# A change to a kernel

A Trainium2 kernel in raw Bass. Each change is traced through the code before it is run; then its result is given, and at the end why.

## The inputs

From the reference program:

~~~python
kernel_name = 'mk_gnn_resnorm_d4_gnn_r64_0ad9c0'
~~~

The reference program's inputs, by name, type and shape:

~~~text
x: float32 [50000, 96]
src: int32 [25000]
dst: int32 [25000]
edge_attr_17: float32 [25000, 17]
edge_attr_32: float32 [25000, 32]
L0_gnn_W1_msg: float32 [96, 96]
L0_gnn_W1_edge: float32 [32, 96]
L0_gnn_W1_root: float32 [96, 96]
L0_gnn_b1: float32 [96]
L0_gnn_W2_msg: float32 [96, 96]
L0_gnn_W2_edge: float32 [32, 96]
L0_gnn_W2_root: float32 [96, 96]
L0_gnn_b2: float32 [96]
L2_gnn_weight: float32 [96, 96]
L2_gnn_bias: float32 [96]
L3_gnn_W1: float32 [96, 17]
L3_gnn_b1: float32 [96]
L3_gnn_W2: float32 [96, 96]
L3_gnn_b2: float32 [96]
L3_gnn_Ws: float32 [96, 96]
L3_gnn_bs: float32 [96]
L3_gnn_Wn: float32 [96, 96]
L3_gnn_bn: float32 [96]
~~~

## The kernel

This version passes the check below. Parts that the changes do not touch are left out, as marked.

~~~python
import numpy as np
import concourse.bass as bass
from concourse import mybir
from concourse.alu_op_type import AluOpType as ALU
from contextlib import ExitStack
F32 = mybir.dt.float32
BF16 = mybir.dt.bfloat16
I32 = mybir.dt.int32
F16 = mybir.dt.float16
U8 = mybir.dt.uint8
ACT = mybir.ActivationFunctionType
AX_X = mybir.AxisListType.X
N, E, D, DE32, DE17 = 50000, 25000, 96, 32, 17
P = 128
TILES = -(-E // P)
EP = TILES * P
CH = 4
CW = CH * P
CHUNKS = TILES // CH
GR = 4
RMAX = -(-CHUNKS // GR)
RW = GR * CW
TX = RMAX * GR * CH
EX = TX * P
TC = TX + 2 * CH
# ... lines 26 to 33 left out
J = 10
BN = P * J
BLOCKS = N // BN
REST = N - BLOCKS * BN
NEG = -3.0e38
# ... lines 39 to 44 stand in the diff
    for c in range(peel * unroll):
        body(c // unroll, c % unroll)
    with eng.Fori(peel, rounds) as r:
        for u in range(unroll):
# ... lines 49 to 51 left out
class Phase:
    def __init__(self, nc, name):
        self.nc, self.name, self.ctx, self.sems = nc, name, ExitStack(), []
    def __enter__(self):
        return self
    def sb(self, name, shape, dt=F32):
        return self.ctx.enter_context(self.nc.sbuf_tensor(f"{self.name}_{name}", shape, dt))
    def ps(self, name, shape, dt=F32):
        return self.ctx.enter_context(self.nc.psum_tensor(f"{self.name}_{name}", shape, dt))
    def sem(self, name):
        s = self.ctx.enter_context(self.nc.semaphore(f"{self.name}_{name}"))
# ... lines 63 to 71 left out
def held(eng, tick):
    eng.sem_inc(tick, 1)
def build(nc, a, out):
    dram = {}
    def scratch(name, shape, dt=F32):
        dram[name] = nc.dram_tensor(f"scr_{name}", shape, dt, kind="Internal").ap()
# ... lines 78 to 81 left out
    agga = scratch("agga", (N, D))
    sorted1, sorted2 = scratch("sorted1", (EP, 2), I32), scratch("sorted2", (EP, 2), I32)
    odeg, ideg, adeg, alast = (scratch(k, (NT,)) for k in ("odeg", "ideg", "adeg", "alast"))
    aggd, aggs = scratch("aggd", (N, D)), scratch("aggs", (N, D))
    c1, x1, x2, x3, fn = (scratch(k, (N, D)) for k in ("c1", "x1", "x2", "x3", "fn"))
    t1 = scratch("t1", (N, T1W))
    sums = [scratch("sums0", (EX, D)), scratch("sums1", (EX, D))]
    keep = ExitStack()
    def sb(name, shape, dt=F32):
        return keep.enter_context(nc.sbuf_tensor(name, shape, dt))
    with keep:
# ... lines 93 to 106 left out
        k1, v1 = sb("k1", [P, TILES], I32), sb("v1", [P, TC], I32)
# ... lines 108 to 112 left out
        w_h = sb("w_h", [P, D])
        w_2 = sb("w_2", [D + 1, D])
        w_s = sb("w_s", [D + 1, D])
        w_n = sb("w_n", [D, D])
        bias_gcn = sb("bias_gcn", [P, D])
        eps = sb("eps", [P, 1])
        zero = sb("zero", [P, J * D])
# ... lines 120 to 137 stand in the diff
            brow = ph.sb("brow", [1, 3, D])
            sF, dF, prv, nxt = (ph.sb(k, [P, TILES], I32) for k in ("sF", "dF", "prv", "nxt"))
            fl = ph.sb("fl", [P, TILES])
            lf = ph.sb("lf", [P, TILES])
# ... lines 142 to 144 left out
            s_c, s_v, s_ld, s_e, s_t, s_cp, s_st = (ph.sem(k) for k in (
                "iota", "dve", "weights_in", "edges_in", "turned", "copied", "stored"))
            full, tail = (P - 1) * TILES, E - (P - 1) * TILES
            with nc.Block() as block:
# ... lines 149 to 158 left out
                def _(dve):
                    nc.vector.memset(zero[:, :], 0.0)
# ... lines 161 to 222 left out
                def _(act):
# ... lines 224 to 232 left out
                    act.dma_start(wt[:, 1, :], a["L3_gnn_Ws"]).then_inc(s_ld, 16)
                    act.dma_start(wt[:, 2, :], a["L3_gnn_Wn"]).then_inc(s_ld, 16)
                    act.dma_start(w_2[D:D + 1, :], row(a["L3_gnn_b2"])).then_inc(s_ld, 16)
                    act.dma_start(brow[:, 0, :], row(a["L3_gnn_bs"])).then_inc(s_ld, 16)
# ... lines 237 to 243 stand in the diff
                raw, rawf = ph.sb("raw", [HALF, 2, P * words], I32), ph.sb("rawf", [HALF, 2, P * words])
                pt = ph.ps("pt", [P, 2 * words, P])
                s_in, s_f, s_t, s_o = (ph.sem(k) for k in ("rows_in", "as_float", "turned", "cols"))
                with nc.Block() as block:
# ... lines 248 to 270 left out
        def digits(keys, high, dig, digi, inact, link):
            if high:
                nc.vector.tensor_scalar(inact[:, :], keys[:, 0:TILES], INACTIVE.bit_length() - 1, None, ALU.arith_shift_right)
                link(nc.vector.tensor_scalar(digi[:, :], keys[:, 0:TILES], INACTIVE - 1, NB.bit_length() - 1,
# ... lines 275 to 277 left out
            else:
                link(nc.vector.tensor_scalar(digi[:, :], keys[:, 0:TILES], NB - 1, None, ALU.bitwise_and))
                link(nc.vector.tensor_copy(dig[:, :], digi[:, :]))
        class Histogram:
            def __init__(self, ph, cols, table, last_table=None, found=None, source=None, tiles=None):
                self.tiles = tiles
                self.cols, self.table, self.last_table, self.found, self.source = cols, table, last_table, found, source
                self.lo, self.hi = ph.sb("lo", [P, TILES]), ph.sb("hi", [P, TILES])
                self.loi, self.hii = ph.sb("loi", [P, TILES], I32), ph.sb("hii", [P, TILES], I32)
                self.ohl = [ph.sb(f"ohl{v}", [P, CH, NB], BF16) for v in range(2)]
                self.hw = NB2 if tiles == "high" else 2 * NH
                self.ohh = [ph.sb(f"ohh{v}", [P, CH, self.hw], BF16) for v in range(2)]
                if tiles is not None:
                    self.classes = ph.sb("classes", [P, TILES], I32)
                    self.per_tile = [ph.ps("tile", [P, 2, NB])] if tiles == "low" else [ph.ps(f"tile{h}", [P, 512]) for h in range(2)]
                self.hist = ph.sb("hist", [NH, 2, NB])
                self.acc = ph.ps("acc", [P, 2, NB])
                self.s_digits, self.s_oh, self.s_mm, self.s_h, self.s_stored = (
                    ph.sem(k) for k in ("digits", "onehots", "added", "hist", "hist_stored"))
                if last_table is not None:
                    self.run, self.ones_row = ph.sb("run", [NH, 2, NB]), ph.sb("ones_row", [NH, NB])
                    self.off, self.total = ph.sb("off", [NH, 2]), ph.sb("total", [1, 2], I32)
                    self.po, self.po2, self.po3 = (ph.ps(k, [P, 512]) for k in ("po", "po2", "po3"))
                    self.s_run, self.s_off, self.s_tot = (ph.sem(k) for k in ("run", "offsets", "totals"))
                if found is not None:
                    self.srct, self.has = ph.sb("srct", [NH, 2, NB]), ph.sb("has", [NH, 2, NB], BF16)
                    self.pth = ph.ps("pth", [NH, 2, CH, P], BF16)
                    self.oht = [ph.sb(f"oht{v}", [NH, 2, CH, P], BF16) for v in range(2)]
                    self.pf = ph.ps("pf", [P, CH, NB])
                    self.junk, self.hit = ph.sb("junk", [P, NB]), ph.sb("hit", [P, CH])
                    self.s_src, self.s_has, self.s_ot, self.s_oc, self.s_lk, self.s_ttr, self.s_hit = (
                        ph.sem(k) for k in ("source_in", "has", "onehots_turned", "onehots_copied", "looked_up",
                                            "reduced", "hits"))
            def dve_before(self, dve):
# ... lines 312 to 317 left out
                if self.tiles == "high":
# ... lines 319 to 328 left out
            def look(self, dve, c, v):
                dve.wait_ge(self.s_lk, c + 1)
                for j in range(CH):
                    if not (isinstance(c, int) and c == 0 and j == 0):
# ... lines 333 to 337 left out
                nc.vector.tensor_copy(self.found[:, bass.ds(c * CH, CH)], self.hit[:, :]).then_inc(self.s_hit, 1)
# ... lines 339 to 350 left out
            def dve_after(self, dve):
# ... lines 352 to 354 left out
                dve.wait_ge(self.s_mm, CHUNKS)
                if self.tiles == "low":
                    nc.vector.tensor_copy(cnt[:, :, 0:NB], self.per_tile[0][0:HALF, :, :])
                elif self.tiles == "high":
# ... lines 359 to 388 left out
            def pe_lookup(self, pe, c, v):
                if isinstance(c, int) and c == 0:
                    pe.wait_ge(self.s_has, 1)
                pe.wait_ge(self.s_oc, c + 1)
                if not (isinstance(c, int) and c == 0):
# ... lines 394 to 399 left out
            def pe_step(self, pe, c, v):
                static = isinstance(c, int)
# ... lines 402 to 410 left out
                for j in range(CH):
                    for h in range(2):
                        last = nc.tensor.matmul(self.acc[0:NH, h, :], self.ohh[v][:, j, h * NH:(h + 1) * NH],
                                                self.ohl[v][:, j, :], start=static and c == 0 and j == 0 and h == 0,
                                                stop=static and c == CHUNKS - 1 and j == CH - 1 and h == 1)
                if self.tiles is not None:
                    for j in range(CH):
                        low = self.tiles == "low"
                        to = self.per_tile[0][0:HALF, j % 2, :] if low else self.per_tile[j % 2][0:HALF, 0:NB2]
                        last = nc.tensor.matmul(to, window[:, bass.ds(HALF - 1 - (2 * c + j // 2), HALF)],
                                                (self.ohl if low else self.ohh)[v][:, j, :],
                                                start=static and c == 0 and j < (1 if low else 2),
                                                stop=static and c == CHUNKS - 1 and j >= (3 if low else 2))
# ... lines 424 to 426 left out
            def pe_after(self, pe):
                if self.found is not None:
                    self.pe_lookup(pe, CHUNKS - 1, (CHUNKS - 1) % 2)
# ... lines 430 to 439 left out
            def act_step(self, act, c, v):
# ... lines 441 to 443 left out
                if not (isinstance(c, int) and c < 2):
# ... lines 445 to 458 left out
        def histogram(name, cols, table, last_table, tiles):
            with Phase(nc, name) as ph:
                h = Histogram(ph, cols, table, last_table, tiles=tiles)
                with nc.Block() as block:
                    @block.vector
                    def _(dve):
                        h.dve_before(dve)
                        sweep(dve, CHUNKS, 2, lambda r, u: h.dve_step(dve, 2 * r + u, u))
                        h.dve_after(dve)
                    @block.tensor
                    def _(pe):
                        sweep(pe, CHUNKS, 2, lambda r, u: h.pe_step(pe, 2 * r + u, u))
                        h.pe_after(pe)
                    @block.sync
                    def _(sp):
                        h.sp_after(sp)
# ... lines 475 to 481 stand in the diff
            LB = 2 if mode == "edge" else 1
            NG = 2 if mode == "first" else 1
            GIN = 64 * NG
            dyn = rounds_of is not None
            with Phase(nc, name) as ph:
                g = [ph.sb(f"g{u}", [P, CH, 2 * D if mode == "first" else P]) for u in range(GR)]
# ... lines 488 to 490 left out
                rows = [ph.sb(f"rows{u}", [P, CH, D]) for u in range(2)]
# ... lines 492 to 494 left out
                side = Histogram(ph, *counted) if counted is not None else None
                NP = 1 if side is not None and side.found is not None else 2
# ... lines 497 to 501 left out
                s_g = [ph.sem(f"gathered{u}") for u in range(GR)]
                s_at = [ph.sem(f"attr_in{u}") for u in range(GR)]
                s_out = [ph.sem(f"out{u}") for u in range(2)]
                s_ready, s_slot, s_f, s_turn, s_te, s_mm, s_scan, s_back, s_rows, s_tick, s_one = (
                    ph.sem(k) for k in ("buffers_ready", "slots", "formed", "turned", "turned_copied", "product",
                                        "scanned", "back", "rows", "tick", "ones_row"))
                s_hid, s_relu, s_w, s_msg, s_half, s_half2 = (
                    ph.sem(k) for k in ("hidden", "relu", "edge_weight", "message", "first_term", "second_term"))
                gw = T1W if mode == "init" else D
                def count(eng):
                    if not dyn:
                        return None, 0
                    n = eng.value_load(rounds_of, min_val=0, max_val=RMAX - 2) + 2
                    o = 0 if first_round_of is None else eng.value_load(first_round_of, min_val=0, max_val=RMAX - 2)
                    return n, o
                def chunks(eng, n, body, tail=1):
                    if n is None:
                        sweep(eng, CHUNKS, GR, body, tail=tail)
# ... lines 520 to 522 left out
                    with eng.Fori(1, n) as r:
                        for u in range(GR):
                            body(r, u)
                def trail(n, k, body):
                    for i in range(k, 0, -1):
                        body(*(divmod(CHUNKS - i, GR) if n is None else (n - 1, GR - i)))
                def behind(r, u, k):
                    return r + (u - k) // GR, (u - k) % GR
                def known(c, least):
                    return isinstance(c, int) and c < least
                with nc.Block() as block:
                    @block.gpsimd
                    def _(pool):
                        n, o = count(pool)
                        def put(r, u):
                            c = GR * r + u
                            pool.wait_ge(s_rows, c + 1)
                            if zeroed is not None and known(c, 1):
                                pool.wait_ge(s_z, zeroed)
                            held(pool, s_tick)
                            for j in range(CH):
                                nc.gpsimd.indirect_dma_start(
                                    target[:, :], bass.IndirectOffsetOnAxis(ap=sslot[u % 2][:, j:j + 1], axis=0),
                                    rows[u % 2][:, j, :], None, bounds_check=N - 1, oob_is_err=False
                                    ).then_inc(s_out[u % 2], 16)
                        def step(r, u):
# ... lines 549 to 555 left out
                            for k, t in enumerate([table, table2][:NG]):
                                for j in range(CH):
                                    nc.gpsimd.indirect_dma_start(
                                        g[u][:, j, k * D:k * D + gw], None, t[:, :],
                                        bass.IndirectOffsetOnAxis(ap=gslot[u][:, k, j:j + 1], axis=0)
# ... lines 561 to 570 left out
                        for u in range(GR):
                            pool.wait_ge(s_g[u], GIN * (-(-(CHUNKS - u) // GR) if n is None else n))
                        if scatter:
                            for u in range(2):
                                pool.wait_ge(s_out[u], 64 * (-(-(CHUNKS - u) // 2) if n is None else 2 * n))
                        held(pool, s_tick)
                    @block.sync
                    def _(sp):
                        n, o = count(sp)
                        if side is not None:
                            side.sp_before(sp)
                        if attr is not None:
                            def load(r, u):
# ... lines 584 to 588 left out
                                if isinstance(c, int) and c == CHUNKS - 1:
# ... lines 590 to 593 left out
                                                 ).then_inc(s_at[u], 16)
                                    sp.dma_start(g[u][0:left - nt * P, nt, D:D + de], attr[c * CW + nt * P:E, :]
                                                 ).then_inc(s_at[u], 16)
                                else:
# ... lines 598 to 603 stand in the diff
                                c = GR * r + u
                                sp.wait_ge(s_rows, c + 1)
                                sp.dma_start(wr[bass.ds(c * CW, CW), :].rearrange("(j p) d -> p j d", p=P),
                                             rows[u % 2][:, :, :]).then_inc(s_out[u % 2], 16)
# ... lines 608 to 611 left out
                        if side is not None:
                            side.sp_after(sp)
                    @block.scalar
                    def _(act):
                        n, o = count(act)
                        def src_of(c):
                            return c * CH if isinstance(o, int) else nc.s_assert_within(
                                c * CH + o * (GR * CH), 0, TC - CH,
                                skip_runtime_bounds_check_because="rounds and first round add up to RMAX")
                        def slot(r, u):
# ... lines 622 to 624 left out
                            if mode == "first":
                                nc.scalar.copy(gslot[u][:, 1, :], gidx2[:, bass.ds(src_of(c), CH)])
                            nc.scalar.copy(gslot[u][:, 0, :], gidx[:, bass.ds(src_of(c), CH)]).then_inc(s_slot, 1)
                        def evict(r, u):
# ... lines 629 to 633 left out
                            if scatter:
                                nc.scalar.copy(sslot[v][:, :], sidx[:, bass.ds(src_of(c), CH)])
                            nc.scalar.copy(rows[v][:, :, :], pr[v % NP][:, 0:CH * D].rearrange("p (j d) -> p j d", d=D)
                                           ).then_inc(s_rows, 1)
                        def step(r, u):
                            c = GR * r + u
                            v = u % 2
                            if n is not None or not (isinstance(c, int) and c >= CHUNKS - 2):
                                slot(*behind(r, u, -2))
                            if mode == "init":
                                act.wait_ge(s_g[u], GIN * (r + 1))
                                nc.scalar.copy(hh[:, bass.ds(c * CH, CH), :], g[u][:, :, 0:D])
                                for k, col in enumerate(cols):
                                    last = nc.scalar.copy(col[:, bass.ds(c * CH, CH)], g[u][:, :, D + k])
# ... lines 648 to 663 left out
                            if side is not None:
                                side.act_step(act, c, v)
# ... lines 666 to 670 left out
                    def _(pe):
# ... lines 672 to 691 left out
                        def step(r, u):
# ... lines 693 to 725 left out
                            if side is not None:
                                side.pe_step(pe, c, v)
                        chunks(pe, n, step)
                        if mode == "edge":
                            back(*divmod(CHUNKS - 2, GR))
                            edge_weight(*divmod(CHUNKS - 1, GR))
                            back(*divmod(CHUNKS - 1, GR))
                        else:
                            trail(n, LB, back)
                        if side is not None:
                            side.pe_after(pe)
                    @block.vector
                    def _(dve):
# ... lines 739 to 741 left out
                        if side is not None:
                            side.dve_before(dve)
                        def form(r, u):
# ... lines 745 to 749 left out
                            tile_ = lambda j: bass.ds(c * CH + j, 1)
                            h_ = lambda j: hh[:, tile_(j), :].rearrange("p o d -> p (o d)")
                            if mode == "first":
# ... lines 753 to 762 left out
                                nc.vector.tensor_tensor(hh[:, bass.ds(c * CH, CH), :], hh[:, bass.ds(c * CH, CH), :],
                                                        g[u][:, :, D:2 * D], ALU.add)
                            for j in range(CH):
                                last = nc.vector.scalar_tensor_tensor(
                                    f[v][:, j, :], g[u][:, j, 0:D], cols[1][:, tile_(j)],
                                    f[v][:, j, :] if mode == "first" else h_(j), ALU.mult, ALU.add)
# ... lines 769 to 777 left out
                        def scan(r, u):
# ... lines 779 to 796 left out
                            at_edge = c * CW if isinstance(o, int) else nc.s_assert_within(
                                c * CW + o * RW, 0, EX - CW,
                                skip_runtime_bounds_check_because="rounds and first round add up to RMAX")
                            nc.vector.tensor_tensor_scan(
                                sc[v][:, :], flags[:, bass.ds(at_edge, CW)], data,
# ... lines 802 to 809 left out
                        def counted_scan(r, u):
                            side.dve_step(dve, GR * r + u, u % 2)
                            scan(r, u)
                        chunks(dve, n, step if formed else scan if side is None else counted_scan)
                        if formed:
                            trail(n, 1, scan)
# ... lines 816 to 828 stand in the diff
                self.ri, self.rpart = (ph.sb(k, [HALF, nb], I32) for k in ("ri", "rpart"))
                self.rhi, self.rlo = ([ph.sb(f"{k}{h}", [HALF, nb], BF16) for h in range(2)] for k in ("rhi", "rlo"))
                self.posf = [ph.sb(f"posf{v}", [P, CH]) for v in range(GR)]
                self.pos = [ph.sb(f"pos{v}", [P, CH], I32) for v in range(GR)]
                self.pay = [ph.sb(f"pay{v}", [P, CH, 2], I32) for v in range(GR)]
                self.pp = [ph.ps(f"pp{i}", [P, 2, 512]) for i in range(2)]
                self.s_link, self.s_pre, self.s_base, self.s_oh, self.s_pos, self.s_red, self.s_rank, self.s_pay, \
                    self.s_tick = (ph.sem(k) for k in ("base_chain", "prefixes", "bases", "onehots", "positions",
                                                       "reduced", "ranked", "payload", "tick"))
                self.s_sc = [ph.sem(f"scattered{v}") for v in range(GR)]
            def dve_before(self, dve):
                nb, acc = self.nb, self.pp[0]
# ... lines 841 to 847 left out
                digits(self.keys, self.high, self.dig, self.digi, self.inact, link)
                link(nc.vector.tensor_copy(self.cntf[:, :], cnt[:, 0, 0:nb]))
                dve.wait_ge(self.s_pre, 1)
                link(nc.vector.tensor_copy(self.tot[:, :], acc[0:HALF, 1, 0:nb]))
                link(nc.vector.tensor_tensor_scan(self.base[:, 1:nb + 1], self.ones_row[:, :], self.tot[:, :], 0.0,
                                                  ALU.mult, ALU.add))
                link(nc.vector.tensor_tensor(self.rf[:, :], acc[0:HALF, 0, 0:nb], self.base[:, 0:nb], ALU.add))
# ... lines 855 to 864 left out
                last.then_inc(self.s_base, 1)
            def rank(self, dve, c, v, r):
                if not (isinstance(c, int) and c < GR):
                    dve.wait_ge(self.s_sc[v], 64 * r)
# ... lines 869 to 877 stand in the diff
                dve.wait_ge(self.s_red, CH * c + CH)
                nc.vector.tensor_copy(self.pos[v][:, :], self.posf[v][:, :]).then_inc(self.s_rank, 1)
            def dve_step(self, dve, c, v, r):
                if not (isinstance(c, int) and c < 2):
                    dve.wait_ge(self.s_rank, c - 1)
                for j in range(CH):
                    last = nc.vector.tensor_scalar(self.oh[v % 2][:, j, :], iota[:, 0:self.nb],
                                                   self.dig[:, bass.ds(c * CH + j, 1)], None, ALU.is_equal)
                last.then_inc(self.s_oh, 1)
                if not (isinstance(c, int) and c == 0):
                    self.rank(dve, c - 1, (v - 1) % GR, r + (v - 1) // GR)
            def dve_after(self, dve):
                self.rank(dve, CHUNKS - 1, (CHUNKS - 1) % GR, (CHUNKS - 1) // GR)
            def pe_before(self, pe):
                nb, acc = self.nb, self.pp[0]
                for s, t in ((0, trib), (1, onesb)):
                    for h in range(2):
                        last = nc.tensor.matmul(acc[0:HALF, s, 0:nb], t[0:HALF, 0:HALF], cnt[:, h, 0:nb],
# ... lines 896 to 898 left out
            def pe_step(self, pe, c, v, r):
                pe.wait_ge(self.s_oh, c + 1)
                for j in range(CH):
                    if j % 2 == 0 and not (isinstance(c, int) and c == 0):
                        pe.wait_ge(self.s_red, CH * c + j - 2)
                    to = self.pp[j // 2][:, j % 2, 0:self.nb]
                    nc.tensor.matmul(to, trib[:, :], self.oh[v % 2][:, j, :], start=True, stop=False)
                    for idn, part in ((ident256, self.rhi), (identb, self.rlo)):
                        last = nc.tensor.matmul(to, idn[0:HALF, bass.ds(2 * c + j // 2, 1)].broadcast_to([HALF, P]),
# ... lines 908 to 910 left out
            def act_step(self, act, c, v, r):
                if not (isinstance(c, int) and c < GR):
                    act.wait_ge(self.s_sc[v], 64 * r)
                nc.scalar.copy(self.pay[v][:, :, 0], self.keys[:, bass.ds(c * CH, CH)])
                nc.scalar.copy(self.pay[v][:, :, 1], self.vals[:, bass.ds(c * CH, CH)]).then_inc(self.s_pay, 1)
            def scatter(self, pool, c, v, r):
# ... lines 917 to 919 left out
                for j in range(CH):
                    nc.gpsimd.indirect_dma_start(
                        self.target[:, :], bass.IndirectOffsetOnAxis(ap=self.pos[v][:, j:j + 1], axis=0),
                        self.pay[v][:, j, :], None).then_inc(self.s_sc[v], 16)
            def pool_step(self, pool, c, v, r):
                if not (isinstance(c, int) and c == 0):
                    self.scatter(pool, c - 1, (v - 1) % GR, r + (v - 1) // GR)
            def pool_after(self, pool):
                self.scatter(pool, CHUNKS - 1, (CHUNKS - 1) % GR, (CHUNKS - 1) // GR)
                for v in range(GR):
                    pool.wait_ge(self.s_sc[v], 64 * -(-(CHUNKS - v) // GR))
        with Phase(nc, "clamp") as ph:
            with nc.Block() as block:
                @block.vector
                def _(dve):
                    nc.vector.tensor_scalar(srcg[:, :], srccol[:, :], float(N - 1), None, ALU.min)
                    for t, fill in ((v1, 0), (lastcol, 0), (slcol, int(SKIP)), (ilcol, int(SKIP))):
                        nc.vector.memset(t[:, :], fill)
        def dense_phase(name, mode, sort=None):
            R = 4
            with Phase(nc, name) as ph:
                kinds = {"conv1": ["x", "aggd"], "conv2": ["c1", "aggd", "x"], "prop": ["x1", "aggs", "agga"],
                         "gcn": ["x2", "aggd"], "edge": ["x3", "aggd"]}[mode]
                product = mode in ("conv1", "conv2", "edge")
                norm = mode != "conv1"
                wgt = {"conv1": w_root[0], "conv2": w_root[1], "edge": w_s}.get(mode)
                tabs = dict(dram, x=a["x"])
                bufs = [[ph.sb(f"in_{k}{u}", [P, J, D]) for k in kinds] for u in range(R)]
                z = [ph.sb(f"z{u}", [P, J, D]) for u in range(R)]
                res = [ph.sb(f"res{u}", [P, J, D]) for u in range(R)]
                extra_w = {"conv2": T1W, "prop": D}.get(mode)
                ext = [ph.sb(f"ext{u}", [P, J, extra_w]) for u in range(R)] if extra_w else None
                bst = [ph.sb(f"bst{u}", [P, J, 6]) for u in range(R)]
                st = [ph.sb(f"st{u}", [P, 8, J]) for u in range(R)]
                if product:
                    xt = [ph.sb(f"xt{u}", [D + 1, J, P]) for u in range(2)]
                    NPT, NPY = (3, 2) if sort is None else (2, 1)
                    pt = [ph.ps(f"pt{i}", [P, 4, P]) for i in range(NPT)]
                    py = [[ph.ps(f"py{u}{i}", [P, 512]) for i in range(2)] for u in range(NPY)]
                side = Radix(ph, *sort) if sort is not None else None
                s_in = [ph.sem(f"in{u}") for u in range(R)]
                s_st = [ph.sem(f"stored{u}") for u in range(R)]
                s_turn, s_xt, s_y, s_add, s_pre, s_prel, s_var, s_std, s_nmr, s_fin, s_ext, s_one = (
                    ph.sem(k) for k in ("turned", "xt", "product", "added", "scaled", "scaled_half",
                                        "variance", "std", "shift", "result", "second", "ones"))
                s_chain, s_inv, s_four, s_first = (ph.sem(k) for k in ("norm_chain", "inverse", "four_turned", "four_copied"))
                n_in, n_out = len(kinds), 1 + (ext is not None)
                out_t = {"conv1": c1, "conv2": x1, "prop": x2, "gcn": x3, "edge": out}[mode]
                ext_t = {"conv2": t1, "prop": fn}.get(mode)
                lag_n = 1
                s_free = s_var if norm else s_fin
                total = BLOCKS + 1
                def shape(c):
                    return (REST, 1) if isinstance(c, int) and c == BLOCKS else (P, J)
                def view(t, c):
                    p, j = shape(c)
                    return t[bass.ds(c * BN, p * j), :].rearrange("(p j) d -> p j d", j=j)
                def at(eng, sem, c, back=0):
                    if isinstance(c, int) and c + 1 - back <= 0:
                        return
                    eng.wait_ge(sem, c + 1 - back)
                def landed(eng, sem, n, c, u, r4):
                    eng.wait_ge(sem[u], 16 * n * (r4 + 1))
                def stages(eng, *listed, beside=None, beside_first=False):
                    def run(r, u):
                        chunk = beside is not None and not (isinstance(r, int) and R * r + u >= CHUNKS)
                        if chunk and beside_first:
                            beside(eng, R * r + u, u, r)
                        for lag, stage in listed:
                            c = R * r + (u - lag)
                            if isinstance(c, int) and not 0 <= c < total:
                                continue
                            stage(c, (u - lag) % R, r + (u - lag) // R)
                        if chunk and not beside_first:
                            beside(eng, R * r + u, u, r)
                    deepest = max([lag for lag, _ in listed], default=0)
                    rounds = BLOCKS // R
                    for s in range(2 * R):
                        run(s // R, s % R)
                    with eng.Fori(2, rounds) as r:
                        for u in range(R):
                            run(r, u)
                    for s in range(rounds * R, max(total + deepest, CHUNKS if beside is not None else 0)):
                        run(s // R, s % R)
                with nc.Block() as block:
                    @block.sync
                    def _(sp):
                        def load(c, u, r4):
                            p, j = shape(c)
# ... lines 1009 to 1011 left out
                        def store(c, u, r4):
                            p, j = shape(c)
                            at(sp, s_fin, c)
                            sp.dma_start(view(out_t, c), res[u][0:p, 0:j, :]).then_inc(s_st[u], 16)
                            if ext is not None:
                                at(sp, s_ext, c)
                                sp.dma_start(view(ext_t, c), ext[u][0:p, 0:j, :]).then_inc(s_st[u], 16)
# ... lines 1019 to 1026 stand in the diff
                            "p (j o) -> p j o", o=1).broadcast_to([p, j, D])
                        def scale_in(c, u, r4):
                            p, j = shape(c)
                            v = bufs[u][1][0:p, 0:j, :]
                            landed(pool, s_in, n_in, c, u, r4)
# ... lines 1032 to 1042 left out
                        def second(c, u, r4):
                            p, j = shape(c)
                            at(pool, s_fin, c)
                            if not (isinstance(c, int) and c < R):
                                pool.wait_ge(s_st[u], 16 * n_out * r4)
                            if mode == "conv2":
                                for n, t in ((D, fac), (D + 1, fac_a), (D + 2, last_n)):
                                    nc.gpsimd.tensor_copy(
                                        ext[u][0:p, 0:j, n], t[0:p, bass.ds(c, 1), 0:j].rearrange("p c j -> p (c j)"))
                            nc.gpsimd.tensor_tensor(ext[u][0:p, 0:j, 0:D], res[u][0:p, 0:j, :],
                                                    wide(rs_ida if mode == "conv2" else rs_od, c, p, j), ALU.mult
# ... lines 1054 to 1059 left out
                        if todo or side is not None:
                            stages(pool, *todo, beside=side and side.pool_step)
                        if side is not None:
                            side.pool_after(pool)
                    @block.tensor
                    def _(pe):
                        def turn(c, u, r4):
                            p, jn = shape(c)
# ... lines 1068 to 1077 left out
                        def root(c, u, r4):
                            p, jn = shape(c)
                            at(pe, s_xt, c)
                            if isinstance(c, int) and c == 0:
# ... lines 1082 to 1087 left out
                        if product:
                            if side is not None:
                                side.pe_before(pe)
                            stages(pe, (0, turn), (1, root), beside=side and side.pe_step)
                    @block.scalar
                    def _(act):
                        def turned(c, u, r4):
                            p, jn = shape(c)
# ... lines 1096 to 1106 left out
                        def std(c, u, r4):
                            p, jn = shape(c)
# ... lines 1109 to 1111 left out
                        def final(c, u, r4):
                            p, jn = shape(c)
                            at(act, s_nmr, c)
                            if not (isinstance(c, int) and c < R):
# ... lines 1116 to 1127 left out
                    def _(dve):
# ... lines 1129 to 1132 left out
                        if side is not None:
                            side.dve_before(dve)
                        def add(c, u, r4):
                            p, jn = shape(c)
# ... lines 1137 to 1148 left out
                            if mode == "conv1":
                                at(dve, s_add, c)
                                if not (isinstance(c, int) and c < R):
# ... lines 1152 to 1154 left out
                        def stats(c, u, r4):
                            p, jn = shape(c)
                            v = z[u][0:p, 0:jn, :]
                            B = [b[0:p, 0:jn, :] for b in bufs[u]]
                            n_chain = 5 if mode in ("conv2", "prop") else 4
# ... lines 1160 to 1164 left out
                            if mode == "conv2":
# ... lines 1166 to 1189 left out
                        def shift(c, u, r4):
                            p, jn = shape(c)
# ... lines 1192 to 1201 left out
                        stages(dve, *todo, beside=side and side.dve_step, beside_first=True)
                        if side is not None:
                            side.dve_after(dve)
        def spread(name, source, flags, width):
            with Phase(nc, name) as ph:
                s_in, s_m = ph.sem("in"), ph.sem("cleared")
                with nc.Block() as block:
                    @block.vector
                    def _(dve):
                        if width > EP:
                            nc.vector.memset(flags[:, EP:width], 0.0).then_inc(s_m, 1)
                    @block.sync
                    def _(sp):
                        sp.dma_start(flags[:, 0:EP], source.rearrange("(p e) -> p e", p=1).broadcast_to([D, EP])
                                     ).then_inc(s_in, 16)
                        sp.wait_ge(s_in, 16)
        conv = ExitStack()
        with conv:
            flags = conv.enter_context(nc.sbuf_tensor("flags_max", [D, EP], BF16))
            spread("flagmax", dflag, flags, EP)
# ... lines 1222 to 1228 stand in the diff
                    columns("colsort1", sorted1.rearrange("e w -> (e w)"), 2, [k1, v1])
        with Phase(nc, "keys") as ph:
            inv, keyf = ph.sb("inv", [P, TILES]), ph.sb("keyf", [P, TILES])
            s_v = ph.sem("dve")
            with nc.Block() as block:
                @block.vector
                def _(dve):
                    nc.vector.tensor_scalar(inv[:, :], active[:, :], 0.0, None, ALU.is_equal).then_inc(s_v, 1)
                    dve.wait_ge(s_v, 1)
                    nc.vector.scalar_tensor_tensor(keyf[:, :], inv[:, :], float(INACTIVE), k1[:, :], ALU.mult, ALU.add
                                                   ).then_inc(s_v, 1)
                    dve.wait_ge(s_v, 2)
                    nc.vector.tensor_copy(k1[:, :], keyf[:, :])
        histogram("hact", k1, adeg, alast, "high")
        with Phase(nc, "factors") as ph:
            od = ph.sb("od", [P, BLOCKS + 1, J])
            has, ad = ph.sb("has", [P, BLOCKS + 1, J]), ph.sb("ad", [P, BLOCKS + 1, J])
            s_in, s_m, s_v, s_a = (ph.sem(k) for k in ("tables_in", "cleared", "dve", "act"))
            with nc.Block() as block:
                @block.sync
                def _(sp):
                    sp.wait_ge(s_m, 1)
                    for t, dst in ((odeg, od), (ideg, rs_id), (alast, last_n), (adeg, ad)):
                        sp.dma_start(dst[:, 0:BLOCKS, :], t[0:BLOCKS * BN].rearrange("(c p j) -> p c j", p=P, j=J)).then_inc(s_in, 16)
                        sp.dma_start(dst[0:REST, BLOCKS, 0:1], t[BLOCKS * BN:N].rearrange("(p j) -> p j", j=1)).then_inc(s_in, 16)
# ... lines 1254 to 1271 left out
                    nc.vector.tensor_tensor(fac[:, :, :], fac[:, :, :], has[:, :, :], ALU.mult).then_inc(s_v, 1)
                    dve.wait_ge(s_v, 4)
                    nc.vector.tensor_tensor(fac_a[:, :, :], fac[:, :, :], ad[:, :, :], ALU.mult)
                @block.scalar
                def _(act):
# ... lines 1277 to 1283 stand in the diff
                pair = ph.sb("pair", [P, TILES, 2], I32)
                prv, nxt = ph.sb("prv", [P, TILES, 2], I32), ph.sb("nxt", [P, TILES, 2], I32)
                fl, lf = ph.sb("fl", [P, TILES]), ph.sb("lf", [P, TILES])
                flb = ph.sb("flb", [P, TILES], U8)
                li, ii = ph.sb("li", [P, TILES], I32), ph.sb("ii", [P, TILES], I32)
                srci, acti = ph.sb("srci", [P, TILES], I32), ph.sb("acti", [P, TILES], I32)
                base, i_f = ph.sb("base", [P, TILES]), ph.sb("i_f", [P, TILES])
                s_m, s_in, s_v, s_st = (ph.sem(k) for k in ("cleared", "in", "dve", "stored"))
                rows2 = sorted2.rearrange("(p j) w -> p j w", p=P)
                flat2 = sorted2
                with nc.Block() as block:
                    @block.vector
                    def _(dve):
                        nc.vector.memset(prv[:, :, :], -1)
                        nc.vector.memset(nxt[:, :, :], -1).then_inc(s_m, 1)
                        nc.vector.tensor_scalar(v1[:, :], v1[:, :], float(N - 1), None, ALU.min)
# ... lines 1300 to 1332 left out
        with prop:
            flags = prop.enter_context(nc.sbuf_tensor("flags_source", [D, EX], U8))
            hh = prop.enter_context(nc.sbuf_tensor("hh", [P, TX, D], F32))
            cols = [prop.enter_context(nc.sbuf_tensor(f"faccol{i}", [P, TX], F32)) for i in range(2)]
# ... lines 1337 to 1343 stand in the diff
            edge_phase("prop1", "first", gidx=lastcol, table=sums[0], gidx2=v1, table2=aggs, hh=hh, cols=cols,
                       wr=sums[1], flags=flags, rounds_of=n_active)
            common = dict(gidx=lastcol, hh=hh, cols=cols, flags=flags, rounds_of=n_active)
            with nc.Fori(0, (K_ITERS - 4) // 2):
                for n in range(2):
                    edge_phase(f"prop{2 + n}", "prop", table=sums[1 - n], wr=sums[n], **common)
            edge_phase("prop8", "prop", table=sums[1], wr=sums[0], **common)
            edge_phase("prop9", "prop", table=sums[0], sidx=slcol, target=agga, **common)
        dense_phase("node3", "prop")
        last = ExitStack()
        with last:
            flags = last.enter_context(nc.sbuf_tensor("flags_dest", [D, EP], U8))
            spread("flagdst", dsame, flags, EP)
            edge_phase("gcn", "gcn", gidx=srcg, table=fn, sidx=dlcol, target=aggd, weight=w_gcn[:, :], flags=flags)
            dense_phase("node4", "gcn")
            edge_phase("edge", "edge", gidx=srcg, table=x3, attr=a["edge_attr_17"], de=DE17, sidx=dlcol, target=aggd,
                       weight=w_n[:, :], flags=flags)
            dense_phase("node5", "edge")
# ... lines 1362 to 1364 left out
def kernel(**inputs):
# ... lines 1366 to 1369 left out
    for name in _INS:
        v = np.ascontiguousarray(inputs[name])
        arrays[f"in_{name}"] = v
        args[name] = nc.dram_tensor(f"in_{name}", v.shape, mybir.dt.from_np(v.dtype), kind="ExternalInput").ap()
    out = nc.dram_tensor("out_0", (N, D), F32, kind="ExternalOutput").ap()
# ... lines 1375 to 1377 left out
~~~

## The check

Each version is built for the chip and then run in the instruction-level simulator with its race detector on. The run must end, and the outputs must be finite and agree with the reference within bounds. A version can fail by a data race, a semaphore race, a deadlock, NaN or inf, wrong values, a read of memory that it has not written, or a refusal by the build. The simulator fills memory that was never written with NaN and refuses most reads of bytes that still belong to an earlier tile.

## Change 1, to the kernel above

~~~diff
--- before.py
+++ after.py
@@ -39,6 +39,7 @@
 K_ITERS, ALPHA, BETA = 10, 0.1, 0.9
 THETA = BETA ** K_ITERS + ALPHA * sum(BETA ** i for i in range(K_ITERS))
 EPS = 1e-5
+ZERO_ROWS = {N: 8, EX: 4}
 T1W = 99
 def sweep(eng, count, unroll, body, peel=1, tail=1):
     rounds = (count - tail) // unroll
@@ -120,18 +121,20 @@
         s_z = keep.enter_context(nc.semaphore("sums_zeroed"))
         rs_id, rs_od, rs_ida, rs_odb, fac, fac_a, last_n = (
             sb(k, [P, BLOCKS + 1, J]) for k in ("rs_id", "rs_od", "rs_ida", "rs_odb", "fac", "fac_a", "last_n"))
-        def put_zeros(eng, tables):
-            for t in tables:
-                if t.shape[0] == N:
-                    v = t[0:BLOCKS * BN, :].rearrange("(c p j) d -> c p (j d)", p=P, j=J)
-                    for c in range(BLOCKS):
-                        eng.dma_start(v[c], zero[:, :]).then_inc(s_z, 16)
-                    eng.dma_start(t[BLOCKS * BN:N, :], zero[0:REST, 0:D]).then_inc(s_z, 16)
-                else:
-                    v = t.rearrange("(p j) d -> p (j d)", p=P)
-                    for c in range(0, TX, J):
-                        w = min(J, TX - c) * D
-                        eng.dma_start(v[:, c * D:c * D + w], zero[:, 0:w]).then_inc(s_z, 16)
+        def put_zeros(eng, t, first, rows, per):
+            eng.dma_start(t[bass.ds(first, rows), :].rearrange("(p j) d -> p (j d)", j=per),
+                          zero[0:rows // per, 0:per * D]).then_inc(s_z, 16)
+        def zeros_of_chunk(eng, t, c):
+            per = ZERO_ROWS[t.shape[0]]
+            first, rows = c * (P * per), P * per
+            if isinstance(c, int) and c == CHUNKS - 1:
+                while first < t.shape[0]:
+                    put_zeros(eng, t, first, min(rows, t.shape[0] - first), per)
+                    first += rows
+            else:
+                put_zeros(eng, t, first, rows, per)
+        def zero_count(*tables):
+            return 16 * sum(-(-t.shape[0] // (P * ZERO_ROWS[t.shape[0]])) for t in tables)
         with Phase(nc, "setup") as ph:
             i32a = ph.sb("i32a", [P, NB2], I32)
             wt = ph.sb("wt", [D, 5, D])
@@ -237,7 +240,8 @@
                     act.dma_start(brow[:, 1, :], row(a["L3_gnn_bn"])).then_inc(s_ld, 16)
                     act.dma_start(w_h[D:D + DE17, :], a["L3_gnn_W1"].rearrange("o k -> k o"), allow_slow_non_contiguous=True).then_inc(s_ld, 16)
                     act.dma_start(w_h[D + DE17:D + DE17 + 1, :], row(a["L3_gnn_b1"])).then_inc(s_ld, 16)
-                    put_zeros(act, [aggd])
+                    for c in range(CHUNKS):
+                        zeros_of_chunk(act, aggd, c)
                     act.wait_ge(s_ld, 16 * 17)
         def columns(name, src, words, outs, convert=None):
             with Phase(nc, name) as ph:
@@ -475,7 +479,7 @@
         def edge_phase(name, mode, gidx=None, table=None, attr=None, de=0, sidx=None, target=None,
                        weight=None, hh=None, cols=None, wr=None, zeroed=None, flags=None,
                        gidx2=None, table2=None, rounds_of=None, first_round_of=None,
-                       counted=None):
+                       counted=None, zero_also=()):
             turn_w = P if mode in ("conv", "edge") else D
             scatter = sidx is not None
             formed = mode in ("prop", "first")
@@ -598,6 +602,8 @@
                                     sp.dma_start(g[u][:, :, D:D + de],
                                                  attr[bass.ds(c * CW, CW), :].rearrange("(j p) d -> p j d", p=P)
                                                  ).then_inc(s_at[u], 16)
+                                for t in zero_also:
+                                    zeros_of_chunk(sp, t, c)
                             chunks(sp, n, load)
                         if wr is not None:
                             def store(r, u):
@@ -816,13 +822,13 @@
                         if side is not None:
                             side.dve_after(dve)
         class Radix:
-            def __init__(self, ph, keys, vals, high, target, zero_rows=()):
+            def __init__(self, ph, keys, vals, high, target):
                 nb = self.nb = NB2 if high else NB
-                self.keys, self.vals, self.high, self.target, self.zero_rows = keys, vals, high, target, zero_rows
+                self.keys, self.vals, self.high, self.target = keys, vals, high, target
                 self.dig, self.digi = ph.sb("dig", [P, TILES]), ph.sb("digi", [P, TILES], I32)
                 self.inact = ph.sb("inact", [P, TILES], I32)
                 self.oh = [ph.sb(f"oh{v}", [P, CH, nb], BF16) for v in range(2)]
-                self.junk = ph.sb("junk", [P, nb])
+                self.junk = [ph.sb(f"junk{j}", [P, nb], BF16) for j in range(CH)]
                 self.base = ph.sb("base", [HALF, nb + 1])
                 self.tot, self.ones_row, self.rf, self.cntf = (ph.sb(k, [HALF, nb]) for k in (
                     "tot", "ones_row", "rf", "cntf"))
@@ -869,9 +875,7 @@
                 for j in range(CH):
                     if j % 2 == 0:
                         dve.wait_ge(self.s_pos, 2 * c + j // 2 + 1)
-                    if not (isinstance(c, int) and c == 0 and j == 0):
-                        dve.wait_ge(self.s_red, CH * c + j)
-                    nc.vector.tensor_tensor_reduce(out=self.junk[:, :], in0=self.oh[v % 2][:, j, :],
+                    nc.vector.tensor_tensor_reduce(out=self.junk[j][:, :], in0=self.oh[v % 2][:, j, :],
                                                    in1=self.pp[j // 2][:, j % 2, 0:self.nb],
                                                    scale=1.0, scalar=0.0, op0=ALU.mult, op1=ALU.add,
                                                    accum_out=self.posf[v][:, j:j + 1]).then_inc(self.s_red, 1)
@@ -1019,8 +1023,6 @@
                         stages(sp, (0, load), (lag_n + 4 if norm else 4, store))
                         for u in range(R):
                             sp.wait_ge(s_st[u], 16 * n_out * (total // R))
-                        if side is not None:
-                            put_zeros(sp, side.zero_rows)
                     @block.gpsimd
                     def _(pool):
                         wide = lambda t, c, p, j: t[0:p, bass.ds(c, 1), 0:j].rearrange("p c j -> p (c j)").rearrange(
@@ -1222,7 +1224,8 @@
             for i, table in enumerate((a["x"], c1)):
                 w_conv_used = w_conv[i][:, :]
                 edge_phase(f"conv{i + 1}", "conv", gidx=srcg, table=table, attr=a["edge_attr_32"], de=DE32, sidx=dlcol,
-                           target=aggd, flags=flags, zeroed=16 * (BLOCKS + 1) if i == 0 else None,
+                           target=aggd, flags=flags, zeroed=zero_count(aggd) if i == 0 else None,
+                           zero_also=[aggs, agga] if i == 0 else sums,
                            counted=(srccol, odeg, None, None, None, "low") if i == 0 else (v1, ideg, None, active, odeg, None))
                 if i == 0:
                     dense_phase("node1", "conv1", sort=(srccol, dstcol, False, sorted1))
@@ -1277,7 +1280,7 @@
                     act.wait_ge(s_v, 1)
                     nc.scalar.activation(rs_od[:, :, :], rs_od[:, :, :], ACT.Sqrt)
                     nc.scalar.activation(rs_id[:, :, :], rs_id[:, :, :], ACT.Sqrt).then_inc(s_a, 1)
-        dense_phase("node2", "conv2", sort=(k1, v1, True, sorted2, [aggs, agga] + sums))
+        dense_phase("node2", "conv2", sort=(k1, v1, True, sorted2))
         columns("colsort2", sorted2.rearrange("e w -> (e w)"), 2, [k1, v1])
         def order_flags():
             with Phase(nc, "runs") as ph:
@@ -1337,7 +1340,7 @@
             spread("flagsrc", ssame, flags, EX)
             n_active = rounds[0:1, 0:1]
             edge_phase("inact", "gcn", gidx=v1, table=t1, sidx=ilcol, target=aggs, flags=flags,
-                       zeroed=16 * (3 * (BLOCKS + 1) + 2 * -(-TX // J)),
+                       zeroed=zero_count(aggd, aggs, agga, *sums),
                        rounds_of=rounds[0:1, 1:2], first_round_of=rounds[0:1, 2:3])
             edge_phase("prop0", "init", gidx=v1, table=t1, hh=hh, cols=cols + [lastcol], wr=sums[0], flags=flags,
                        rounds_of=n_active)
~~~

### Trace

1. The diff, hunk by hunk.
 - `ZERO_ROWS = {N: 8, EX: 4}`: rows per partition for one zeroing DMA.
 - `put_zeros`, `zeros_of_chunk`, `zero_count`: zeroing is cut into one DMA per chunk. They touch `zero`, the tables and `s_z`.
 - Setup, `act`: `aggd` is zeroed by a loop over `CHUNKS`.
 - `edge_phase` gains `zero_also`, and `sp` zeroes those tables inside `load`.
 - `Radix`: `zero_rows` goes; `junk` becomes four BF16 buffers; a wait on `s_red` goes from `rank`.
 - `dense_phase`: the zeroing at the end of `sp` goes.
 - conv1: `zeroed=zero_count(aggd)`, `zero_also=[aggs, agga]`; conv2: `zero_also=sums`.
 - node2 loses its table list; `inact` waits for the new total.

2. Constants. TILES = 196, EP = 25088, CW = 512, CHUNKS = 49, RMAX = 13, TX = 208, EX = 26624. BLOCKS = 39, REST = 80.

3. Do the pieces cover the tables? For N rows, per = 8 and rows = 1024. c = 0 covers 0 to 1023 and c = 20 starts at 20480. c = 48 starts at 49152 with min(1024, 848) = 848 rows, which is 106 partitions of 8. That is 49 DMAs, matching ceil(50000/1024) = 49. For EX, rows = 512; c = 0..47 give 48 DMAs, and c = 48 gives starts 24576, 25088, 25600 and 26112, four more. 52 × 512 = 26624. Counts and coverage agree.

4. Source operand: `zero` is `[P, J * D]`, 960 wide; slices are 8 × 96 = 768 or 384. Both fit, with 128 or 106 partitions. It is written by `nc.vector.memset(zero[:, :], 0.0)` in setup. The wait ahead of the DMAs on `act` is in lines left out; the removed call stood at the same place and read the same buffer, so the diff moves no read ahead of it.

5. Does `load` reach the last chunk as an integer? `sweep(eng, CHUNKS, GR, body, tail=tail)` gives rounds = 48 // 4 = 12: a peeled round 0, `Fori(1, 12)`, then c = 48 static. The `while` branch therefore runs once, and the loop body uses a register start through `bass.ds`, at most 47 × 1024 = 48128. In bounds.

6. `inact` total: 16 × (3 × 49 + 2 × 52) = 16 × 251 = 4016. Increments: aggd 49 in setup, aggs and agga 98 in conv1, sums 104 in conv2. The sum is 251 DMAs, so that wait needs every increment. No other addition to `s_z` is printed, so that wait is met only when all five tables have landed.

7. Removing the zeroing from `dense_phase`: `put_zeros(sp, side.zero_rows)` carried no wait that anything else used. `sums[0]` is first written by prop0, after `inact` has waited for 4016. `aggs` is scattered into by `inact` after that same wait. Closed.

8. `rank` without the inner wait. Four `tensor_tensor_reduce` ops write `junk[0]` to `junk[3]` and four different columns of `posf[v]`. Could chunk c + 1 overwrite `junk[0]` while chunk c still writes it? `dve.wait_ge(self.s_red, CH * c + CH)` follows the four, so all are finished. For c = 0 it asks 4, for c = 1 it asks 8. The PE waits, `CH * c + j - 2`, give 2 and 4 at c = 1; VectorE is a strict FIFO, so 2 means ops j = 0, 1. These hold.

9. BF16 `junk`: positions reach about 25000, which BF16 cannot hold, but `junk` is never read; `posf` stays fp32 through `accum_out`. The Trainium skill describes VectorE compute as fp32 internally and does not say that the sum is taken after the output cast. Whether the builder objects to a BF16 `out` beside an fp32 accumulator is not shown. This stays a residual risk. Space rises little: four BF16 rows against one fp32 row.

10. The conv1 wait on `s_z`. `pool` does, at c = 0 only: `pool.wait_ge(s_z, zeroed)` with zeroed = 16 × 49 = 784. It guards the first scatter into `target=aggd`. Which increments can make 784? In setup `act` issues 49 DMAs on `aggd`, and the setup code ends with `act.wait_ge(s_ld, 16 * 17)`, which does not wait for `s_z`.

11. In conv1 `sp` runs `for t in zero_also: zeros_of_chunk(sp, t, c)` from c = 0, each `.then_inc(s_z, 16)`. Is that ordered after the pool's wait? `load` for c = 0 issues attributes and then two zeroing DMAs. The pool reaches its wait only after `pool.wait_ge(s_rows, c + 1)`, that is after chunk 0 has been gathered, multiplied, scanned and evicted. Slots `g[0..3]` let `sp` issue c = 0 to 3 first, so about 8 DMAs on `aggs` and `agga`, 128 counts, may already be posted. No printed line puts an `s_z` wait on `sp`; lines 584 to 588 are left out.

12. So with 41 of 49 `aggd` DMAs landed, 656 + 128 = 784 and the wait passes with `aggd` rows still being zeroed. Does issue order close this? The Trainium skill states that DMAs are not completed in order across engines or queues, and that two DMAs in flight sharing one semaphore let a later one's early increments fill an earlier one's count. The `aggd` DMAs come from the ACT queue and the others from SP, so no order follows. Do phase ends close it? Lines 63 to 71 are left out, and the purpose of `zeroed` is precisely that setup leaves the DMAs in flight. Formerly only `aggd` DMAs could have touched `s_z` before this wait: the others were issued in node2, after conv1.

13. conv2 adds to `s_z` with no waiter in that phase, and `inact` waits for the full sum. No second fault there.

14. Weighing. Coverage, counts, `junk` reuse and the later wait hold. The fault met first is the conv1 wait for 784, which increments from `aggs` and `agga` can also meet. Its consequence, a scatter racing a zero write on `aggd`, lies behind the same wait, so a semaphore race is the expected report. The remaining doubts are an unseen drain at phase end and the BF16 `out` check.

Verdict before the run: it fails with a semaphore race (chance of passing: 24 in 100).

### Result

The version failed with a semaphore race.

~~~text
SemaphoreRace: Pool (I-484) waits for semaphore $100 sums_zeroed >= 784, which can be met by Activation (I-140) (incremented it to 16), Activation (I-141) (incremented it to 32), Activation (I-142) (incremented it to 48), Activation (I-143) (incremented it to 64), Activation (I-144) (incremented it to 80), Activation (I-145) (incremented it to 96), Activation (I-146) (incremented it to 112), Activation (I-147) (incremented it to 128), Activation (I-148) (incremented it to 144), Activation (I-149) (incremented it to 160), Activation (I-150) (incremented it to 176), Activation (I-151) (incremented it to 192), Activation (I-152) (incremented it to 208), Activation (I-153) (incremented it to 224), Activation (I-154) (incremented it to 240), Activation (I-155) (incremented it to 256), Activation (I-156) (incremented it to 272), Activation (I-157) (incremented it to 288), Activation (I-158) (i
~~~

## Trying a fix

Steps 10 to 12 found this. Pool's `sums_zeroed >= 784` should count only Activation's 49 `aggd` DMAs (I-140 onward); the printed list is cut before any SP entry. The repair tried here orders SP's `zero_also` increments behind those 49, before the first of them.

~~~diff
--- before.py
+++ after.py
@@ -603,4 +603,6 @@
                                                  attr[bass.ds(c * CW, CW), :].rearrange("(j p) d -> p j d", p=P)
                                                  ).then_inc(s_at[u], 16)
+                                if zero_also and zeroed is not None and known(c, 1):
+                                    sp.wait_ge(s_z, zeroed)
                                 for t in zero_also:
                                     zeros_of_chunk(sp, t, c)
~~~

At chunk 0 SP now waits for 784 before it adds to the semaphore, so every later increment comes after the 49 that Pool counts. The 49 DMAs depend on nothing in conv1, so no deadlock follows. conv2 has no waiter, and the final 4016 still needs all 251 DMAs. The BF16 `junk` output and the removed `s_red` wait have not been shown to pass and remain the main risks. Chance of passing: 80 in 100.

The patched version passed the check.

The run confirms that one SP wait for 784, ahead of the first `zero_also` DMA, removes the reported race; the patched version was not run on a chip. The patch cures the fault. It gives up overlap: SP's attribute loads after chunk 0 also wait for all `aggd` zeros. A separate semaphore for `aggd` would avoid that. The BF16 `junk` hunk and the removed `s_red` wait passed together with the rest, and neither was tested alone.

## Why change 1 failed

A wait for part of a semaphore's final total is sound when each increment outside that part is ordered after the wait, or after the increments that the wait counts. The patch supplies the second order.

In the version before, the wait stood too, but the printed calls that zeroed the other tables ran in node2, after conv1.

The rule for the chip is in the Trainium skill's page "DMA: Bandwidth & Descriptors": DMAs in flight that share a semaphore can fill one another's count. By it a chip could scatter into rows still to be zeroed (not run).

The trace in hindsight. Steps 10 to 12 decided it. Recounted: 49 × 16 = 784, 41 × 16 + 128 = 784, 251 × 16 = 4016, 52 pieces for EX.

In step 8 the numbers 4, 8, 2 and 4 hold.

Steps 11 and 12 rest partly on left-out lines: those before the attribute load, and the phase's end. The report shows that no unseen line closes the race. The patched version keeps every hunk of change 1 and adds one wait, so the BF16 `junk` doubt of step 9 is settled for build and simulator.

To carry over. When DMAs that increment a semaphore are moved to an earlier phase, check each wait on it for less than the final total: the moved increments must be ordered after that wait, or after all the increments that it counts.
